# A change to a kernel

A Trainium2 kernel in Tile for eight cores. Each change is traced through the code before it is run; then its result is given, and at the end why.

## The inputs

From the reference program:

~~~python
kernel_name = 'mk_flamingo_gated_d1_seqx_r4_e72141'
~~~

The reference program's inputs, by name, type and shape, before any split over the cores:

~~~text
x: bfloat16 [8, 512, 256]
ctx_512: bfloat16 [8, 1601, 128]
g_xattn: bfloat16 [1]
g_ffn: bfloat16 [1]
L0_xattn_Wk: bfloat16 [256, 256]
L0_xattn_bk: bfloat16 [256]
L0_xattn_Wq: bfloat16 [256, 256]
L0_xattn_bq: bfloat16 [256]
L0_xattn_Wv: bfloat16 [256, 256]
L0_xattn_bv: bfloat16 [256]
L0_xattn_Wck: bfloat16 [128, 256]
L0_xattn_bck: bfloat16 [256]
L0_xattn_Wcq: bfloat16 [256, 256]
L0_xattn_bcq: bfloat16 [256]
L0_xattn_Wcv: bfloat16 [128, 256]
L0_xattn_bcv: bfloat16 [256]
L0_xattn_Wp: bfloat16 [256, 256]
L0_xattn_bp: bfloat16 [256]
L0_ffn_router_W: bfloat16 [2, 256, 6]
L0_ffn_router_b: bfloat16 [2, 6]
L0_ffn_gate_bias: bfloat16 [2, 6]
L0_ffn_exp_Wup: bfloat16 [6, 256, 256]
L0_ffn_exp_bup: bfloat16 [6, 256]
L0_ffn_exp_Wg: bfloat16 [6, 256, 256]
L0_ffn_exp_bg: bfloat16 [6, 256]
L0_ffn_exp_Wdown: bfloat16 [6, 256, 256]
L0_ffn_exp_bdown: bfloat16 [6, 256]
L0_ffn_share_Wup: bfloat16 [256, 512]
L0_ffn_share_bup: bfloat16 [512]
L0_ffn_share_Wg: bfloat16 [256, 256]
L0_ffn_share_bg: bfloat16 [256]
L0_ffn_share_Wdown: bfloat16 [256, 256]
L0_ffn_share_bdown: bfloat16 [256]
L0_ffn_norm_w: bfloat16 [2, 256]
~~~

## The kernel

This version passes the check below. Parts that the changes do not touch are left out, as marked.

~~~python
import concourse.bass as bass
from concourse import mybir
BF = mybir.dt.bfloat16
F32 = mybir.dt.float32
I32 = mybir.dt.int32
H16 = mybir.dt.float16
F32R = mybir.dt.float32r
AF = mybir.ActivationFunctionType
OP = mybir.AluOpType
AX = mybir.AxisListType
PSUM = bass.MemoryType.PSUM
T = 512
NK = 1601
NKT = 13
SAFE2 = (60.0 / 0.25) ** 2
H = 16
E = 6
def input_shard_spec():
    b = ("core_a", "core_b", "hbm")
    return {"x": (b, None, None), "ctx_512": (b, None, None)}
def kernel(tc, ins, outs):
    nc = tc.nc
    out = outs[0]
    ctxs = []
    def pool(**kw):
        c = tc.tile_pool(**kw)
        p = c.__enter__()
        ctxs.append(c)
        return p
    cst = pool(name="cst", bufs=1)
    wrk = pool(name="wrk", bufs=2)
    pp = pool(name="pp", bufs=5)
    ps_s = pool(name="ps_s", bufs=2, space=PSUM)
    ps_a = pool(name="ps_a", bufs=2, space=PSUM)
    ps_m = pool(name="ps_m", bufs=2, space=PSUM)
    def mm_tile(shape, dt=F32):
        return ps_m.tile(shape, dt, name="mm", tag="mm")
    ident = cst.tile([128, 128], BF, name="ident")
    nc.gpsimd.memset(ident[:], 0.0)
    nc.gpsimd.affine_select(out=ident[:], in_=ident[:], compare_op=OP.not_equal, fill=1.0, base=0,
                            pattern=[[-1, 128]], channel_multiplier=1)
    rows1 = cst.tile([8, 128], BF, name="rows1")
    ctx_sb = cst.tile([128, NKT, 128], BF, name="ctx_sb")
    nc.vector.memset(ctx_sb[:, 12, :], 0.0)
    identh = cst.tile([128, 128], H16, name="identh")
    nc.gpsimd.memset(identh[:], 0.0)
    nc.gpsimd.affine_select(out=identh[:], in_=identh[:], compare_op=OP.not_equal, fill=1.0, base=0,
                            pattern=[[-1, 128]], channel_multiplier=1)
    ones_r = cst.tile([1, 128], H16, name="ones_r")
    nc.vector.memset(ones_r[:], 1.0)
    zrow = cst.tile([1, 512], BF, name="zrow")
    nc.vector.memset(zrow[:], 0.0)
    blk = cst.tile([128, 8], F32, name="blk")
    nc.vector.tensor_reduce(blk[:], ident[:].rearrange("p (a b) -> p a b", b=16), op=OP.add, axis=AX.X)
    blkw = cst.tile([128, 216], BF, name="blkw")
    nc.gpsimd.memset(blkw[:], 0.0)
    ones32 = cst.tile([32, 128], BF, name="ones32")
    nc.vector.memset(ones32[:], 1.0)
    x_sb = cst.tile([128, 4, 256], BF, name="x_sb")
# ... lines 60 to 62 left out
    def load_w(name, rows=256, cols=256, eng=None):
        t = cst.tile([128, rows // 128, cols], BF, name="w_" + name)
        (eng or nc.sync).dma_start(out=t[:], in_=ins[name][:, :].rearrange("(c p) n -> p c n", p=128))
        return t
# ... lines 67 to 81 left out
    rows2 = cst.tile([34, 128], BF, name="rows2")
# ... lines 83 to 89 left out
    bprow = cst.tile([1, 256], BF, name="bprow")
    ld(out=bprow[:], in_=ins["L0_xattn_bp"][:].unsqueeze(0))
    bdn = cst.tile([8, 256], BF, name="bdn")
# ... lines 93 to 95 left out
    gts = cst.tile([128, 2], BF, name="gts")
    ld(out=gts[:, 0:1], in_=ins["g_xattn"][:].partition_broadcast(128))
    ld(out=gts[:, 1:2], in_=ins["g_ffn"][:].partition_broadcast(128))
    rbb = cst.tile([128, 2, 2, 6], BF, name="rbb")
    ld(out=rbb[:, :, 0, :], in_=ins["L0_ffn_router_b"][:, :].partition_broadcast(128))
    ld(out=rbb[:, :, 1, :], in_=ins["L0_ffn_gate_bias"][:, :].partition_broadcast(128))
    nwb = cst.tile([128, 2, 256], BF, name="nwb")
    ld(out=nwb[:], in_=ins["L0_ffn_norm_w"][:, :].partition_broadcast(128))
    rw = cst.tile([128, 2, 2, 6], BF, name="rw")
# ... lines 105 to 107 left out
    bqk = cst.tile([128, 8], F32, name="bqk")
    nc.vector.tensor_copy(bqk[:], pt[:, 0:8])
    mhalf = cst.tile([128, 2], F32, name="mhalf")
    nc.gpsimd.memset(mhalf[:], -0.5)
    def rsqrt(dst, src, n, tag):
        if tag != "m":
            nc.gpsimd.tensor_tensor(dst, src, mhalf[:, 0:n], op=OP.pow)
            return
        hb = wrk.tile([128, n], F32, name="rs_h", tag="rs_h" + tag)
        nc.vector.tensor_scalar(hb[:], src, -0.5, None, op0=OP.mult)
        i = wrk.tile([128, n], I32, name="rs_i", tag="rs_i" + tag)
        nc.vector.tensor_scalar(i[:], src.bitcast(I32), 1, None, op0=OP.logical_shift_right)
        nc.vector.tensor_scalar(i[:], i[:], -1.0, float(0x5F3759DF), op0=OP.mult, op1=OP.add)
        y = i[:].bitcast(F32)
        for it in range(2):
            t = wrk.tile([128, n], F32, name="rs_t", tag="rs_t" + tag)
            nc.vector.tensor_tensor(t[:], y, y, op=OP.mult)
            nc.vector.tensor_tensor(t[:], t[:], hb[:], op=OP.mult)
            o = dst if it == 1 else wrk.tile([128, n], F32, name="rs_y", tag="rs_y" + tag)[:]
            nc.vector.scalar_tensor_tensor(o, t[:], 1.5, y, op0=OP.add, op1=OP.mult)
            y = o
    def layernorm(dsts, srcs, tag):
        n = len(srcs)
        mv = wrk.tile([128, n, 2], F32, name="ln_mv", tag="ln_mv" + tag)
        for i in range(n):
            st = wrk.tile([128, 6], F32, name="ln_st", tag="ln_st")
            nc.vector.bn_stats(st[:], srcs[i])
            nc.vector.bn_aggr(mv[:, i, :], st[:])
        ve = wrk.tile([128, n], F32, name="ln_ve", tag="ln_ve" + tag)
        nc.vector.tensor_scalar(ve[:], mv[:, :, 1], 1e-5, None, op0=OP.add)
        r = wrk.tile([128, n], F32, name="ln_r", tag="ln_r" + tag)
        rsqrt(r[:], ve[:], n, tag)
        for i in range(n):
            nc.vector.tensor_scalar(dsts[i], srcs[i], mv[:, i, 0:1], r[:, i:i + 1], op0=OP.subtract, op1=OP.mult)
    xn = cst.tile([128, 4, 256], H16, name="xn")
    xnT = cst.tile([128, 2, T], H16, name="xnT")
    def ln_half(ch, eng):
        ts = range(2 * ch, 2 * ch + 2)
        layernorm([xn[:, t, :] for t in ts], [x_sb[:, t, :] for t in ts], "a")
        ptx = mm_tile([128, 2, 256], H16)
        for c in range(2):
            for u, t in enumerate(ts):
                nc.tensor.transpose(ptx[:, c, 128 * u:128 * u + 128], xn[:, t, 128 * c:128 * c + 128], identh[:])
        eng(xnT[:, :, 256 * ch:256 * ch + 256], ptx[:])
    ctxT = cst.tile([128, NKT * 128], BF, name="ctxT")
    def ctx_t(q, eng):
        n = 4 if q < 3 else 1
        ptx = mm_tile([128, 512], BF)
        for t in range(n):
            nc.tensor.transpose(ptx[:, 128 * t:128 * t + 128], ctx_sb[:, 4 * q + t, :], ident[:])
        eng(ctxT[:, 512 * q:512 * q + 128 * n], ptx[:, 0:128 * n])
    ctx_t(0, nc.scalar.copy)
    ln_half(0, nc.vector.tensor_copy)
    identf = cst.tile([128, 128], F32, name="identf")
    nc.gpsimd.tensor_copy(identf[:], identh[:])
    nc.gpsimd.tensor_copy(blkw[:, 104:112], blk[:])
    def vec_bias(dst, src, col):
        nc.vector.tensor_scalar(dst, src, bqk[:, col:col + 1], None, op0=OP.add)
    def act_bias(dst, src, col):
        nc.scalar.activation(dst, src, AF.Identity, bias=bqk[:, col:col + 1])
    qz = {k: [cst.tile([128, 2, 8, 256], H16, name=f"qz{k}{G}", tag=f"qz{k}{G}") for G in range(2)] for k in "sc"}
    kT = {"s": [cst.tile([128, T], H16, name=f"kT{G}") for G in range(2)],
          "c": [cst.tile([128, NKT * 128], H16, name=f"ckT{G}") for G in range(2)]}
    for G in range(2):
        nc.gpsimd.memset(kT["c"][G][:, NK:], 0.0)
    vS = cst.tile([128, 4, H, 17], H16, name="vS")
    vC = cst.tile([128, NKT, H, 17], H16, name="vC")
    nc.gpsimd.memset(vS[:, :, :, 16], 1.0)
    nc.gpsimd.memset(vC[:, :, :, 16], 1.0)
    qraw = {k: [cst.tile([128, T], H16, name=f"q{k}{G}") for G in range(2)] for k in "sc"}
    def proj_x(w, G, ch, bi, dst, evac=None):
        p = mm_tile([128, 256])
        for c in range(2):
            nc.tensor.matmul(p[:], w[:, c, 128 * G:128 * G + 128], xnT[:, c, 256 * ch:256 * ch + 256],
                             start=(c == 0), stop=(c == 1))
        (evac or vec_bias)(dst[:, 256 * ch:256 * ch + 256], p[:], bi + G)
    def proj_q(kind, G, ch, evac=None):
        w, bi = (wq, 0) if kind == "s" else (wcq, 2)
        proj_x(w, G, ch, bi, qraw[kind][G], evac)
    def mask_q(kind, G, ch, heads):
        for h in heads:
            nc.vector.tensor_scalar(qz[kind][G][:, ch, h, :], qraw[kind][G][:, 256 * ch:256 * ch + 256],
                                    blk[:, h:h + 1], None, op0=OP.mult)
    def proj_k(G, ch, evac=None):
        proj_x(wk, G, ch, 4, kT["s"][G], evac)
    def proj_ck(G, q, evac=None):
        n = 512 if q < 3 else NK - 1536
        p = mm_tile([128, 512])
        nc.tensor.matmul(p[:, 0:n], wck[:, 0, 128 * G:128 * G + 128], ctxT[:, 512 * q:512 * q + n], start=True, stop=True)
        (evac or vec_bias)(kT["c"][G][:, 512 * q:512 * q + n], p[:, 0:n], 6 + G)
    def proj_vs(ch):
        t = 2 * ch
        p = mm_tile([128, 2, 256])
        for u in range(2):
            for c in range(2):
                nc.tensor.matmul(p[:, u, :], xnT[:, c, 128 * (t + u):128 * (t + u) + 128], wv[:, c, :],
                                 start=(c == 0), stop=(c == 1))
        nc.vector.tensor_copy(vS[:, t:t + 2, :, 0:16], p[:].rearrange("p t (h d) -> p t h d", d=16))
    def proj_vc(t):
        m = min(2, NKT - t)
        p = mm_tile([128, 2, 256])
        for u in range(m):
            nc.tensor.matmul(p[:, u, :], ctxT[:, 128 * (t + u):128 * (t + u) + 128], wcv[:, 0, :], start=True, stop=True)
        nc.vector.tensor_copy(vC[:, t:t + m, :, 0:16], p[:, 0:m, :].rearrange("p t (h d) -> p t h d", d=16))
# ... lines 212 to 226 left out
    def need_pv(kind, kt):
        if kind == "c" and kt % 2 == 0:
            proj_vc(kt)
        elif kind == "s" and kt == 0:
            proj_vs(0)
    flag_i = cst.tile([1, 1], I32, name="flag_i")
    flag_v = []
    def phase_a_fill():
# ... lines 235 to 274 left out
        for i in range(npc + 2):
            if i < npc:
                sq = wrk.tile([128, 512], BF, name="sq", tag="sq", bufs=3)
# ... lines 278 to 288 left out
        nm = wrk.tile([8 * npc, 1], F32, name="nm", tag="nm", bufs=1)
        nc.vector.tensor_reduce(nm[:], pn[:], op=OP.max, axis=AX.X)
        yield
        yield
        p = mm_tile([1, 8 * npc])
        nc.tensor.matmul(p[:], nm[:], identf[0:8 * npc, 0:8 * npc], start=True, stop=True)
        yield
        row = wrk.tile([1, 14, 8], F32, name="nrow", tag="nrow", bufs=1)
        nc.vector.tensor_copy(row[:, 0:npc, :].rearrange("p a b -> p (a b)"), p[:])
        for i in (8, 10, 12):
            nc.vector.tensor_tensor(row[:, 6:8, :], row[:, 6:8, :], row[:, i:i + 2, :], op=OP.max)
        nc.vector.tensor_tensor(row[:, 0:4, :], row[:, 0:4, :], row[:, 4:8, :], op=OP.mult)
        f1 = wrk.tile([1, 2], BF, name="f1", tag="f1", bufs=1)
        f2 = wrk.tile([1, 1], F32, name="f2", tag="f2", bufs=1)
        nc.vector.tensor_reduce(f2[:], row[:, 0:4, :], op=OP.max, axis=AX.XY)
        nc.vector.tensor_scalar(f2[:], f2[:], SAFE2, None, op0=OP.is_le)
        nc.vector.tensor_scalar(f1[:, 0:1], f2[:], -1.0, 1.0, op0=OP.mult, op1=OP.add)
        nc.vector.tensor_copy(flag_i[:], f1[:, 0:1])
        yield
        yield
        yield
        with tc.high_priority():
            flag_v.append(nc.values_load(flag_i[0:1, 0:1], min_val=0, max_val=1))
        yield
    bff = cst.tile([128, 34], F32, name="bff")
    bfh = cst.tile([128, 34], F32, name="bfh")
    brow = cst.tile([1, 256], H16, name="brow")
    tg = cst.tile([128, 2], F32, name="tg")
    rwf = cst.tile([128, 2, 2, 6], F32, name="rwf")
    def ffn_prep():
        pt = mm_tile([128, 64], BF)
        nc.tensor.transpose(pt[:, 0:34], rows2[:], ident[0:34, 0:34])
        nc.vector.tensor_copy(bff[:], pt[:, 0:34])
        nc.vector.tensor_scalar(bfh[:], bff[:], 0.5, None, op0=OP.mult)
        yield
        bvs = cst.tile([128, 2], H16, name="bvs")
        nc.vector.tensor_tensor(bvs[:], bff[:, 30:32], bff[:, 32:34], op=OP.add)
        pb = mm_tile([1, 256])
        for c in range(2):
            nc.tensor.matmul(pb[:], bvs[:, c:c + 1], wp[:, c, :], start=(c == 0), stop=(c == 1))
        nc.vector.tensor_tensor(brow[:], pb[:], bprow[:], op=OP.add)
        yield
        nc.scalar.activation(tg[:], gts[:], AF.Tanh)
        nc.gpsimd.tensor_copy(rwf[:], rw[:])
        yield
    def tile_r(name, cols=256):
        return cst.tile([128, 2, cols], F32R, name="w_" + name)
    def load_r(t, name, e=None):
        src = ins[name][:, :] if e is None else ins[name][e, :, :]
        nc.gpsimd.tensor_copy(t[0:1, 0, 0:1], kT["c"][0][0:1, 0:1])
        nc.gpsimd.dma_start(out=t[:], in_=src.rearrange("(c p) n -> p c n", p=128))
    swup = tile_r("swup", 512)
    swg = tile_r("swg")
# ... lines 342 to 344 left out
    for n in ("Wup", "Wg", "Wdown"):
        ew[n] = [cst.tile([128, 2, 256], F32R, name=f"e{n}{e}") for e in range(E)]
    sel = cst.tile([8, 8, 128], H16, name="sel")
    def weight_loads():
        load_r(swup, "L0_ffn_share_Wup")
        yield
        load_r(swg, "L0_ffn_share_Wg")
        yield
        load_r(swd, "L0_ffn_share_Wdown")
        yield
        for e in range(E):
            for n in ("Wup", "Wg", "Wdown"):
                load_r(ew[n][e], "L0_ffn_exp_" + n, e)
                yield
            if e == 0:
                nc.gpsimd.tensor_scalar(swdh[:], swd[:].bitcast(F32), 0.5, None, op0=OP.mult)
                nc.gpsimd.memset(sel[:], 0.0)
                nc.gpsimd.affine_select(out=sel[:], in_=sel[:], compare_op=OP.not_equal, fill=1.0, base=0,
                                        pattern=[[-1, 8], [0, 128]], channel_multiplier=1)
                yield
    every = cst.tile([128, 8, 512], BF, name="every")
    def attention(chs, ys, mT=None, first=False, last_acc=None, deferred=None):
        W, nt = 256, 2
# ... lines 368 to 380 left out
        def scores(i):
# ... lines 382 to 384 left out
            sc = ps_s.tile([128, 4, 256], F32, name="sc", tag="sc")
# ... lines 386 to 390 left out
            else:
                for j in range(4):
                    r = 16 * (kind == "c") + 4 * g + j
                    mrow = wrk.tile([32, 256], BF, name="mrow", tag="mrow")
# ... lines 395 to 398 left out
        def exps(i):
            ch, g, b0, b1, kind, kt, qs, w = items[i]
            q0 = 256 * ch
            sc = scs.pop(i)
            p = pp.tile([128, 4, 256], BF, name="p", tag="p")
            nc.scalar.activation(p[:, :, 0:w], sc[:, :, 0:w], AF.Exp, scale=0.25)
            if kind == "s" and kt * 128 >= q0:
                nc.gpsimd.affine_select(out=p[:, :, 0:128], in_=p[:, :, 0:128],
                                        pattern=[[0, 4], [1, 128]], base=0, channel_multiplier=-1,
                                        compare_op=OP.is_ge, fill=0.0)
            return p
        def pv(i, p):
# ... lines 411 to 414 left out
            elif b0:
                at = ps_a.tile([128, 512], F32, name="acc", tag="acc")
# ... lines 417 to 419 left out
            if b0:
                nc.tensor.matmul(at[:, 0:ncol], zrow[:, 0:128], zrow[:, 0:ncol],
                                 start=True, stop=False, skip_group_check=True)
            acc = at[:, 0:ncol].rearrange("p (a b c d) -> p a b c d", a=nt, b=2, c=4)
            rows = 65 if (kind == "c" and kt == 12) else 128
            v = vS if kind == "s" else vC
            for j in range(4):
                for u in range(w // 128):
                    qt = (qs - q0) // 128 + u
                    nc.tensor.matmul(acc[:, qt, 0 if kind == "s" else 1, j, :],
                                     p[0:rows, j, 128 * u:128 * u + 128],
                                     v[0:rows, kt, 4 * g + j, :],
                                     start=False, stop=False, skip_group_check=True)
            y = ys[ch]
            def finish():
                rc = wrk.tile([128, nt * 8], F32, name="rc", tag="rc")
                af = acc.rearrange("p a b c d -> p (a b c) d")
                nc.vector.reciprocal(rc[:], af[:, :, 16])
                ym = wrk.tile([128, nt, 2, 64], F32, name="ym", tag="ym")
                nc.vector.tensor_tensor(ym[:].rearrange("p a b (c d) -> p (a b c) d", d=16), af[:, :, 0:16],
                                        rc[:].unsqueeze(2).to_broadcast([128, nt * 8, 16]), op=OP.mult)
                nc.gpsimd.tensor_tensor(y[:, :, 64 * g:64 * g + 64], ym[:, :, 0, :], ym[:, :, 1, :], op=OP.add)
            if b1:
                if ch == 1 and g == 3:
                    if deferred is not None:
                        deferred.extend([finish, at])
                else:
                    finish()
        def prep(fn, i):
            if first and 0 <= i < n0:
                fn(items[i][4], items[i][5])
# ... lines 451 to 467 left out
    def row_max():
        mT = cst.tile([32, T], BF, name="mT")
        for qt in range(4):
            m = wrk.tile([128, 32], F32, name="mx", tag="mx", bufs=1)
            for h in range(16):
                G = h // 8
                lq = {k: qz[k][G][:, qt // 2, h % 8, 128 * (qt % 2):128 * (qt % 2) + 128] for k in "sc"}
                n = 128 * qt + 128
                sc = ps_s.tile([128, 4, 256], F32, name="sc", tag="sc")
                s1 = sc[:].rearrange("p a b -> p (a b)")
                nc.tensor.matmul(s1[:, 0:n], lq["s"], kT["s"][G][:, 0:n], start=True, stop=True)
                st = wrk.tile([128, 512], F32, name="mst", tag="yz", bufs=1)
                nc.vector.tensor_copy(st[:, 0:n], s1[:, 0:n])
                nc.gpsimd.affine_select(out=st[:, n - 128:n], in_=st[:, n - 128:n], pattern=[[-1, 128]], base=0,
                                        channel_multiplier=1, compare_op=OP.is_ge, fill=-3.0e38)
                nc.vector.tensor_reduce(m[:, h:h + 1], st[:, 0:n], op=OP.max, axis=AX.X)
                mc = wrk.tile([128, 4], F32, name="mxc", tag="mxc")
                for q in range(4):
                    nq = 512 if q < 3 else NK - 1536
                    if q % 2 == 0:
                        sc = ps_s.tile([128, 4, 256], F32, name="sc", tag="sc")
                        s1 = sc[:].rearrange("p a b -> p (a b)")
                    o = 512 * (q % 2)
                    nc.tensor.matmul(s1[:, o:o + nq], lq["c"], kT["c"][G][:, 512 * q:512 * q + nq], start=True, stop=True)
                    nc.vector.tensor_reduce(mc[:, q:q + 1], s1[:, o:o + nq], op=OP.max, axis=AX.X)
                nc.vector.tensor_reduce(m[:, 16 + h:17 + h], mc[:], op=OP.max, axis=AX.X)
            mb = wrk.tile([128, 32], BF, name="mxb", tag="mxb", bufs=1)
            nc.vector.tensor_scalar(mb[:], m[:], -1.0, None, op0=OP.mult)
            pm = mm_tile([32, 128], BF)
            nc.tensor.transpose(pm[:], mb[:], ident[:])
            nc.vector.tensor_copy(mT[:, 128 * qt:128 * qt + 128], pm[:])
        return mT
    def attn_post(q0, y, res, tail):
        W, nt = 256, 2
        yT = wrk.tile([128, 2, W], H16, name="yT", tag="yT")
        pty = mm_tile([128, 2, W], H16)
        for u in range(nt):
            for c in range(2):
                nc.tensor.transpose(pty[:, c, 128 * u:128 * u + 128], y[:, u, 128 * c:128 * c + 128], identh[:])
        nc.vector.tensor_copy(yT[:], pty[:])
        yield
        yield
        x1 = wrk.tile([128, nt, 256], F32, name="x1", tag="x1")
        for u in range(nt):
            po = mm_tile([128, 256])
            for c in range(2):
                nc.tensor.matmul(po[:], yT[:, c, 128 * u:128 * u + 128], wp[:, c, :], start=(c == 0), stop=False)
            nc.tensor.matmul(po[:], ones_r[:], brow[:], start=False, stop=True)
            nc.vector.scalar_tensor_tensor(x1[:, u, :], po[:], tg[:, 0:1], x_sb[:, q0 // 128 + u, :],
                                           op0=OP.mult, op1=OP.add)
        yield
        xf = wrk.tile([128, nt, 256], F32, name="xf", tag="xf")
        layernorm([xf[:, u, :] for u in range(nt)], [x1[:, u, :] for u in range(nt)], "b" if tail else "m")
        res.append((x1, xf))
        for _ in range(4):
            yield
    def to_T(xf, W):
        nt = W // 128
        xfT = wrk.tile([128, 2, W], F32, name="xfT", tag="xfT", bufs=1)
        xfR = wrk.tile([128, 2, W], F32R, name="xfR", tag="xfR", bufs=1)
        ptx = mm_tile([128, 2, W])
        for u in range(nt):
            for c in range(2):
                nc.tensor.transpose(ptx[:, c, 128 * u:128 * u + 128], xf[:, u, 128 * c:128 * c + 128], identf[:])
        nc.vector.tensor_copy(xfR[:], ptx[:])
        nc.scalar.copy(xfT[:], ptx[:])
        return xfT, xfR
    def ffn(x1, xf, q0, W, ob, tail):
        nt = W // 128
        for j in range(2):
            hbs, hws, pgts, avs = {}, {}, {}, {}
            wT = wrk.tile([8, W], H16, name="wT", tag="wT")
            wB = wrk.tile([128, E, W], H16, name="wB", tag="wB", bufs=1)
            wb = wrk.tile([128, nt, 8], H16, name="wb", tag="wb")
            xfT, xfR = to_T(xf, W)
            z = ps_a.tile([128, nt, 256], F32, name="z", tag="acc")
            nc.tensor.matmul(z[:].rearrange("p a b -> p (a b)"), zrow[:, 0:128], zrow[:, 0:nt * 256],
                             start=True, stop=False, skip_group_check=True)
            yield
            yield
            def router():
                pg = mm_tile([128, nt, 8])
                for u in range(nt):
                    for c in range(2):
                        nc.tensor.matmul(pg[:, u, 0:6], xfT[:, c, 128 * u:128 * u + 128], rwf[:, j, c, :],
                                         start=(c == 0), stop=(c == 1))
                gb = wrk.tile([128, nt, 2, 8], F32, name="gb", tag="gb")
                nc.vector.memset(gb[:, :, :, 6:8], -1e30)
                nc.vector.tensor_tensor(gb[:, :, 0, 0:6], pg[:, :, 0:6],
                                        rbb[:, j, 0, :].unsqueeze(1).to_broadcast([128, nt, 6]), op=OP.add)
                nc.vector.tensor_tensor(gb[:, :, 1, 0:6], gb[:, :, 0, 0:6],
                                        rbb[:, j, 1, :].unsqueeze(1).to_broadcast([128, nt, 6]), op=OP.add)
                m8 = wrk.tile([128, nt, 8], F32, name="m8", tag="m8")
                selw = wrk.tile([128, nt, 6], F32, name="selw", tag="selw")
                gm = wrk.tile([128, nt, 6], F32, name="gm", tag="gm")
                sm = wrk.tile([128, nt], F32, name="sm", tag="sm")
                for u in range(nt):
                    nc.vector.max(m8[:, u, :], gb[:, u, 1, :])
                for u in range(nt):
                    nc.vector.tensor_scalar(selw[:, u, :], gb[:, u, 1, 0:6], m8[:, u, 1:2], 0.5, op0=OP.is_ge, op1=OP.mult)
                nc.vector.tensor_tensor(gm[:], selw[:], gb[:, :, 0, 0:6], op=OP.mult)
                nc.vector.tensor_reduce(sm[:], gm[:], op=OP.add, axis=AX.X)
                nc.vector.tensor_tensor(gm[:], gb[:, :, 0, 0:6], sm[:].unsqueeze(2).to_broadcast([128, nt, 6]), op=OP.subtract)
                nc.scalar.activation(gm[:], gm[:], AF.Tanh)
                nc.vector.scalar_tensor_tensor(wb[:, :, 0:6], gm[:], 1.0, selw[:], op0=OP.add, op1=OP.mult)
                nc.vector.memset(wb[:, :, 6:8], 1.0)
            def router_t():
                ptw = mm_tile([8, W], H16)
                for u in range(nt):
                    nc.tensor.transpose(ptw[:, 128 * u:128 * u + 128], wb[:, u, :], identh[:])
                nc.vector.tensor_copy(wT[:], ptw[:])
            def spread(e):
                pw = mm_tile([128, 2, W])
                for u in range(2):
                    nc.tensor.matmul(pw[:, u, :], sel[:, e + u, :], wT[:], start=True, stop=True)
                if tail:
                    nc.scalar.copy(wB[:, e:e + 2, :], pw[:])
                else:
                    nc.vector.tensor_scalar(wB[:, e:e + 2, :], pw[:], 0.5, None, op0=OP.mult)
            def bias_down():
                for u in range(nt):
                    nc.tensor.matmul(z[:, u, :], wT[:, 128 * u:128 * u + 128], bdn[:], start=False, stop=False,
                                     skip_group_check=True)
            def wsel(e):
                if e < E:
                    return (lambda hc, ic: ew["Wup"][e][:, hc, 128 * ic:128 * ic + 128],
                            lambda ic, jc: ew["Wg"][e][:, ic, 128 * jc:128 * jc + 128],
                            lambda ic: ew["Wdown"][e][:, ic, :], 2 * e, 12 + 2 * e)
                q = e - E
                return (lambda hc, ic: swup[:, hc, 256 * q + 128 * ic:256 * q + 128 * ic + 128],
                        lambda ic, jc: swg[:, ic, 128 * jc:128 * jc + 128],
                        lambda ic: (swd if tail else swdh)[:, ic, :], 24 + 2 * q, 28)
            def up_(e):
                up, gw, dn, bu, bg = wsel(e)
                if tail:
                    sct = ps_s.tile([128, 4, 256], F32, name="sc", tag="sc")
                    ph = sct[:, 0:2, :]
                    pgts[e] = sct[:, 2:4, :]
                else:
                    ph = mm_tile([128, 2, W])[:]
                for ic in range(2):
                    for hc in range(2):
                        nc.tensor.matmul(ph[:, ic, :], up(hc, ic), xfR[:, hc, :], start=(hc == 0), stop=(hc == 1))
                hb = wrk.tile([128, 2, W], F32R, name="hb", tag="hb", bufs=3)
                for ic in range(2):
                    if tail and (e >= E or ic == 1):
                        nc.scalar.activation(hb[:, ic, :], ph[:, ic, :], AF.Identity, bias=bff[:, bu + ic:bu + ic + 1])
                    else:
                        nc.vector.tensor_scalar(hb[:, ic, :], ph[:, ic, :], bff[:, bu + ic:bu + ic + 1], None, op0=OP.add)
                hbs[e] = hb
                if e < E:
                    hw = wrk.tile([128, 2, W], F32, name="gh", tag="gh", bufs=3)
                    nc.gpsimd.tensor_tensor(hw[:], hb[:].bitcast(F32), wB[:, e, :].unsqueeze(1).to_broadcast([128, 2, W]),
                                            op=OP.mult)
                    hws[e] = hw
            def gate_(e):
                up, gw, dn, bu, bg = wsel(e)
                hb = hbs.pop(e)
                pgt = pgts.pop(e) if tail else mm_tile([128, 2, W])[:]
                for jc in range(2):
                    for ic in range(2):
                        nc.tensor.matmul(pgt[:, jc, :], gw(ic, jc), hb[:, ic, :], start=(ic == 0), stop=(ic == 1))
                sg = wrk.tile([128, 2, W], F32, name="sg", tag="sg", bufs=2)
                av = wrk.tile([128, 2, W], F32R, name="av", tag="av", bufs=3)
                if tail:
                    for jc in range(2):
                        nc.scalar.activation(sg[:, jc, :], pgt[:, jc, :], AF.Silu, bias=bff[:, bg + jc:bg + jc + 1])
                    nc.vector.tensor_tensor(av[:], sg[:], hws.pop(e)[:] if e < E else hb[:].bitcast(F32), op=OP.mult)
                else:
                    hw = hws.pop(e) if e < E else wrk.tile([128, 2, W], F32, name="gh", tag="gh", bufs=3)
                    hsrc = hw[:] if e < E else hb[:].bitcast(F32)
                    for jc in range(2):
                        nc.scalar.activation(sg[:, jc, :], pgt[:, jc, :], AF.Tanh, bias=bfh[:, bg + jc:bg + jc + 1], scale=0.5)
                        nc.vector.scalar_tensor_tensor(hw[:, jc, :], pgt[:, jc, :], bff[:, bg + jc:bg + jc + 1],
                                                       hsrc[:, jc, :], op0=OP.add, op1=OP.mult)
                    nc.vector.scalar_tensor_tensor(av[:], sg[:], 1.0, hw[:], op0=OP.add, op1=OP.mult)
                avs[e] = av
            def down_(e):
                up, gw, dn, bu, bg = wsel(e)
                av = avs.pop(e)
                for u in range(nt):
                    for ic in range(2):
                        nc.tensor.matmul(z[:, u, :], av[:, ic, 128 * u:128 * u + 128], dn(ic), start=False,
                                         stop=False, skip_group_check=True)
            plan = ("U6 R U7 G6 - G7 W D6 - P0 D7 U0 P2 U1 G0 P4 U2 G1 - D0 U3 G2 D1 U4 G3 D2 U5 G4 D3 - G5 D4 B - D5"
                    if tail else
                    "U6 R - G6 U7 - - G7 - W P0 D6 U0 P2 - U1 G0 D7 P4 U2 G1 - D0 U3 G2 - D1 U4 G3 - D2 U5 G4 - D3 G5 - B D4 - - D5")
            for op in plan.split():
                n = int(op[1:]) if len(op) > 1 else 0
                {"U": lambda: up_(n), "G": lambda: gate_(n), "D": lambda: down_(n), "R": router, "W": router_t,
                 "P": lambda: spread(n), "B": bias_down, "-": lambda: None}[op[0]]()
                yield
            yz = wrk.tile([128, nt, 256], F32, name="yz", tag="yz", bufs=1)
            mv = wrk.tile([128, nt, 2], F32, name="rm_mv", tag="rm_mv")
            for u in range(nt):
                nc.vector.tensor_tensor(yz[:, u, :], z[:, u, :], xf[:, u, :], op=OP.add)
                st = wrk.tile([128, 6], F32, name="rm_st", tag="rm_st")
                nc.vector.bn_stats(st[:], yz[:, u, :])
                nc.vector.bn_aggr(mv[:, u, :], st[:])
            ms = wrk.tile([128, nt], F32, name="ms", tag="ms")
            nc.vector.tensor_tensor(ms[:], mv[:, :, 0], mv[:, :, 0], op=OP.mult)
            nc.vector.scalar_tensor_tensor(ms[:], ms[:], 1e-6, mv[:, :, 1], op0=OP.add, op1=OP.add)
            r = wrk.tile([128, nt], F32, name="rm_r", tag="rm_r")
            rsqrt(r[:], ms[:], nt, "c" if tail else "m")
            xf = wrk.tile([128, nt, 256], F32, name="xf2", tag=f"xf2{j}", bufs=1)
            for u in range(nt):
                nc.vector.scalar_tensor_tensor(xf[:, u, :], yz[:, u, :], r[:, u:u + 1], nwb[:, j, :],
                                               op0=OP.mult, op1=OP.mult)
            for _ in range(5):
                yield
        for u in range(nt):
            nc.vector.scalar_tensor_tensor(ob[:, 256 * u:256 * u + 256], xf[:, u, :], tg[:, 1:2], x1[:, u, :],
                                           op0=OP.mult, op1=OP.add)
    def gather(ob, q0, W):
        nt = W // 128
        ev = (cst.tile([128, 8, 512], BF, name="every0", tag="qzc0") if q0 == 0 else every)[:]
        with tc.collective(replica_groups=[list(range(8))], shared_outs=[ev], sems=1) as cc:
            (recv,) = cc.sems
            cc.remote_dma_broadcast_einops(ev, ob[:], remote_sem=recv, repeat="R p f -> S p R f")
            cc.wait_inc(recv, 16, acquire=[ev])
        for b in range(8):
            nc.sync.dma_start(out=out[b, q0:q0 + W, :].rearrange("(u p) c -> p u c", p=128),
                              in_=ev[:, b, :].rearrange("p (u c) -> p u c", c=256))
    def weave(main, *fills):
        fills = [[g, ratio, -ratio * start] for g, ratio, start in fills]
        for _ in main:
            for f in fills:
                if f[0] is None:
                    continue
                f[2] += f[1]
                while f[2] >= 1.0 and f[0] is not None:
                    f[2] -= 1.0
                    try:
                        next(f[0])
                    except StopIteration:
                        f[0] = None
        for f in fills:
            if f[0] is not None:
                for _ in f[0]:
                    pass
    def chain(*gs):
        for g in gs:
            yield from g
    r = []
    obs = [cst.tile([128, 512], BF, name=f"ob{i}") for i in range(2)]
    y0 = cst.tile([128, 2, 256], H16, name="y0")
    y1 = cst.tile([128, 2, 256], H16, name="y1")
    def post_ffn():
        yield
        yield from attn_post(0, y0, r, False)
        yield from ffn(r[0][0], r[0][1], 0, 256, obs[0], False)
    PE, POOL = mybir.EngineType.PE, mybir.EngineType.Pool
    fin = []
    ys = [y0, y1]
    with tc.manual_schedule(engines={PE}):
        weave(attention([0, 1], ys, first=True, deferred=fin), (ffn_prep(), 0.2, 30), (phase_a_fill(), 0.8, 6),
              (weight_loads(), 0.6, 3), (post_ffn(), 1.7, 61))
    with tc.If(flag_v[0] > 0, preferred_fallthrough_block=True):
        mT = row_max()
        for _ in attention([0], ys, mT):
            pass
        rs = []
        for _ in attn_post(0, y0, rs, True):
            pass
        for _ in ffn(rs[0][0], rs[0][1], 0, 256, obs[0], True):
            pass
        for _ in attention([1], ys, mT, last_acc=fin[1]):
            pass
    warm = wrk.tile([128, 1], F32, name="warm", tag="warm", bufs=1)
    nc.scalar.activation(warm[:], tg[:, 0:1], AF.Silu)
    with tc.manual_schedule(engines={POOL}):
        fin[0]()
        for _ in attn_post(256, y1, r, True):
            pass
        for i, _ in enumerate(ffn(r[1][0], r[1][1], 256, 256, obs[1], True)):
            if i == 36:
                gather(obs[0], 0, 256)
    gather(obs[1], 256, 256)
    for c in reversed(ctxs):
        c.__exit__(None, None, None)
~~~

## The check

Each version is built for the chip and then run in the instruction-level simulator with its race detector on. The run must end, and the outputs must be finite and agree with the reference within bounds. A version can fail by a data race, a semaphore race, a deadlock, NaN or inf, wrong values, a read of memory that it has not written, or a refusal by the build. The simulator fills memory that was never written with NaN and refuses most reads of bytes that still belong to an earlier tile. Tile gives a tile its slot at its first write; tiles of one tag take their slots in the order in which the code first writes them, while other ready work may be reordered; a deadlock over slots is found when the kernel is built.

## Change 1, to the kernel above

~~~diff
--- before.py
+++ after.py
@@ -48,6 +48,8 @@
                             pattern=[[-1, 128]], channel_multiplier=1)
     ones_r = cst.tile([1, 128], H16, name="ones_r")
     nc.vector.memset(ones_r[:], 1.0)
+    zfull = cst.tile([128, 512], BF, name="zfull")
+    nc.gpsimd.memset(zfull[:], 0.0)
     zrow = cst.tile([1, 512], BF, name="zrow")
     nc.vector.memset(zrow[:], 0.0)
     blk = cst.tile([128, 8], F32, name="blk")
@@ -126,7 +128,7 @@
             o = dst if it == 1 else wrk.tile([128, n], F32, name="rs_y", tag="rs_y" + tag)[:]
             nc.vector.scalar_tensor_tensor(o, t[:], 1.5, y, op0=OP.add, op1=OP.mult)
             y = o
-    def layernorm(dsts, srcs, tag):
+    def layernorm(dsts, srcs, tag, zero=None):
         n = len(srcs)
         mv = wrk.tile([128, n, 2], F32, name="ln_mv", tag="ln_mv" + tag)
         for i in range(n):
@@ -134,7 +136,10 @@
             nc.vector.bn_stats(st[:], srcs[i])
             nc.vector.bn_aggr(mv[:, i, :], st[:])
         ve = wrk.tile([128, n], F32, name="ln_ve", tag="ln_ve" + tag)
-        nc.vector.tensor_scalar(ve[:], mv[:, :, 1], 1e-5, None, op0=OP.add)
+        if zero is None:
+            nc.vector.tensor_scalar(ve[:], mv[:, :, 1], 1e-5, None, op0=OP.add)
+        else:
+            nc.vector.tensor_scalar(ve[:], mv[:, :, 1], 1e-5, zero, op0=OP.add, op1=OP.add)
         r = wrk.tile([128, n], F32, name="ln_r", tag="ln_r" + tag)
         rsqrt(r[:], ve[:], n, tag)
         for i in range(n):
@@ -307,19 +312,22 @@
         yield
         yield
         yield
-        with tc.high_priority():
+        ET = mybir.EngineType
+        with tc.manual_schedule(engines={ET.PE, ET.DVE, ET.Activation}):
             flag_v.append(nc.values_load(flag_i[0:1, 0:1], min_val=0, max_val=1))
+            nc.vector.tensor_copy(rwf[:], rw[:])
+            nc.scalar.activation(bfh[:], bff[:], AF.Copy, scale=0.5)
         yield
     bff = cst.tile([128, 34], F32, name="bff")
     bfh = cst.tile([128, 34], F32, name="bfh")
     brow = cst.tile([1, 256], H16, name="brow")
     tg = cst.tile([128, 2], F32, name="tg")
-    rwf = cst.tile([128, 2, 2, 6], F32, name="rwf")
+    rwf = cst.tile([128, 2, 2, 6], F32R, name="rwf")
     def ffn_prep():
         pt = mm_tile([128, 64], BF)
         nc.tensor.transpose(pt[:, 0:34], rows2[:], ident[0:34, 0:34])
         nc.vector.tensor_copy(bff[:], pt[:, 0:34])
-        nc.vector.tensor_scalar(bfh[:], bff[:], 0.5, None, op0=OP.mult)
+        nc.scalar.activation(tg[:], gts[:], AF.Tanh)
         yield
         bvs = cst.tile([128, 2], H16, name="bvs")
         nc.vector.tensor_tensor(bvs[:], bff[:, 30:32], bff[:, 32:34], op=OP.add)
@@ -327,9 +335,6 @@
         for c in range(2):
             nc.tensor.matmul(pb[:], bvs[:, c:c + 1], wp[:, c, :], start=(c == 0), stop=(c == 1))
         nc.vector.tensor_tensor(brow[:], pb[:], bprow[:], op=OP.add)
-        yield
-        nc.scalar.activation(tg[:], gts[:], AF.Tanh)
-        nc.gpsimd.tensor_copy(rwf[:], rw[:])
         yield
     def tile_r(name, cols=256):
         return cst.tile([128, 2, cols], F32R, name="w_" + name)
@@ -434,10 +439,12 @@
             def finish():
                 rc = wrk.tile([128, nt * 8], F32, name="rc", tag="rc")
                 af = acc.rearrange("p a b c d -> p (a b c) d")
-                nc.vector.reciprocal(rc[:], af[:, :, 16])
+                with tc.high_priority():
+                    nc.vector.reciprocal(rc[:], af[:, :, 16])
                 ym = wrk.tile([128, nt, 2, 64], F32, name="ym", tag="ym")
-                nc.vector.tensor_tensor(ym[:].rearrange("p a b (c d) -> p (a b c) d", d=16), af[:, :, 0:16],
-                                        rc[:].unsqueeze(2).to_broadcast([128, nt * 8, 16]), op=OP.mult)
+                with tc.high_priority():
+                    nc.vector.tensor_tensor(ym[:].rearrange("p a b (c d) -> p (a b c) d", d=16), af[:, :, 0:16],
+                                            rc[:].unsqueeze(2).to_broadcast([128, nt * 8, 16]), op=OP.mult)
                 nc.gpsimd.tensor_tensor(y[:, :, 64 * g:64 * g + 64], ym[:, :, 0, :], ym[:, :, 1, :], op=OP.add)
             if b1:
                 if ch == 1 and g == 3:
@@ -497,7 +504,7 @@
             nc.tensor.transpose(pm[:], mb[:], ident[:])
             nc.vector.tensor_copy(mT[:, 128 * qt:128 * qt + 128], pm[:])
         return mT
-    def attn_post(q0, y, res, tail):
+    def attn_post(q0, y, res, tail, zero=None):
         W, nt = 256, 2
         yT = wrk.tile([128, 2, W], H16, name="yT", tag="yT")
         pty = mm_tile([128, 2, W], H16)
@@ -517,20 +524,20 @@
                                            op0=OP.mult, op1=OP.add)
         yield
         xf = wrk.tile([128, nt, 256], F32, name="xf", tag="xf")
-        layernorm([xf[:, u, :] for u in range(nt)], [x1[:, u, :] for u in range(nt)], "b" if tail else "m")
+        layernorm([xf[:, u, :] for u in range(nt)], [x1[:, u, :] for u in range(nt)], "b" if tail else "m", zero)
         res.append((x1, xf))
         for _ in range(4):
             yield
     def to_T(xf, W):
         nt = W // 128
-        xfT = wrk.tile([128, 2, W], F32, name="xfT", tag="xfT", bufs=1)
+        xfT = wrk.tile([128, 2, W], F32R, name="xfT", tag="xfT", bufs=1)
         xfR = wrk.tile([128, 2, W], F32R, name="xfR", tag="xfR", bufs=1)
         ptx = mm_tile([128, 2, W])
         for u in range(nt):
             for c in range(2):
                 nc.tensor.transpose(ptx[:, c, 128 * u:128 * u + 128], xf[:, u, 128 * c:128 * c + 128], identf[:])
         nc.vector.tensor_copy(xfR[:], ptx[:])
-        nc.scalar.copy(xfT[:], ptx[:])
+        nc.vector.tensor_tensor(xfT[:], ptx[:], xfR[:].bitcast(F32), op=OP.subtract)
         return xfT, xfR
     def ffn(x1, xf, q0, W, ob, tail):
         nt = W // 128
@@ -539,18 +546,24 @@
             wT = wrk.tile([8, W], H16, name="wT", tag="wT")
             wB = wrk.tile([128, E, W], H16, name="wB", tag="wB", bufs=1)
             wb = wrk.tile([128, nt, 8], H16, name="wb", tag="wb")
-            xfT, xfR = to_T(xf, W)
             z = ps_a.tile([128, nt, 256], F32, name="z", tag="acc")
             nc.tensor.matmul(z[:].rearrange("p a b -> p (a b)"), zrow[:, 0:128], zrow[:, 0:nt * 256],
                              start=True, stop=False, skip_group_check=True)
+            if tail:
+                for _ in range(12):
+                    nc.tensor.matmul(z[:].rearrange("p a b -> p (a b)"), zfull[:, 0:128], zfull[:], start=False, stop=False,
+                                     skip_group_check=True)
+            xfT, xfR = to_T(xf, W)
+            yield
             yield
             yield
             def router():
                 pg = mm_tile([128, nt, 8])
                 for u in range(nt):
-                    for c in range(2):
-                        nc.tensor.matmul(pg[:, u, 0:6], xfT[:, c, 128 * u:128 * u + 128], rwf[:, j, c, :],
-                                         start=(c == 0), stop=(c == 1))
+                    for i in range(4):
+                        xs, c = (xfR, xfT)[i // 2], i % 2
+                        nc.tensor.matmul(pg[:, u, 0:6], xs[:, c, 128 * u:128 * u + 128], rwf[:, j, c, :],
+                                         start=(i == 0), stop=(i == 3))
                 gb = wrk.tile([128, nt, 2, 8], F32, name="gb", tag="gb")
                 nc.vector.memset(gb[:, :, :, 6:8], -1e30)
                 nc.vector.tensor_tensor(gb[:, :, 0, 0:6], pg[:, :, 0:6],
@@ -600,26 +613,27 @@
             def up_(e):
                 up, gw, dn, bu, bg = wsel(e)
                 if tail:
-                    sct = ps_s.tile([128, 4, 256], F32, name="sc", tag="sc")
-                    ph = sct[:, 0:2, :]
-                    pgts[e] = sct[:, 2:4, :]
-                else:
-                    ph = mm_tile([128, 2, W])[:]
+                    if e % 2 == 0:
+                        sct = ps_s.tile([128, 4, 256], F32, name="sc", tag="sc")
+                        pgts[e], pgts[e + 1] = sct[:, 0:2, :], sct[:, 2:4, :]
+                ph = mm_tile([128, 2, W])[:]
                 for ic in range(2):
                     for hc in range(2):
                         nc.tensor.matmul(ph[:, ic, :], up(hc, ic), xfR[:, hc, :], start=(hc == 0), stop=(hc == 1))
-                hb = wrk.tile([128, 2, W], F32R, name="hb", tag="hb", bufs=3)
+                hb = wrk.tile([128, 2, W], F32R, name="hb", tag="hb", bufs=4)
                 for ic in range(2):
                     if tail and (e >= E or ic == 1):
                         nc.scalar.activation(hb[:, ic, :], ph[:, ic, :], AF.Identity, bias=bff[:, bu + ic:bu + ic + 1])
                     else:
                         nc.vector.tensor_scalar(hb[:, ic, :], ph[:, ic, :], bff[:, bu + ic:bu + ic + 1], None, op0=OP.add)
                 hbs[e] = hb
-                if e < E:
-                    hw = wrk.tile([128, 2, W], F32, name="gh", tag="gh", bufs=3)
-                    nc.gpsimd.tensor_tensor(hw[:], hb[:].bitcast(F32), wB[:, e, :].unsqueeze(1).to_broadcast([128, 2, W]),
-                                            op=OP.mult)
-                    hws[e] = hw
+            def hw_(e):
+                hb = hbs[e]
+                hw = (pp.tile([128, 2, W], F32, name="hw", tag="p") if tail else
+                      wrk.tile([128, 2, W], F32, name="gh", tag="gh", bufs=2))
+                nc.gpsimd.tensor_tensor(hw[:], hb[:].bitcast(F32), wB[:, e, :].unsqueeze(1).to_broadcast([128, 2, W]),
+                                        op=OP.mult)
+                hws[e] = hw
             def gate_(e):
                 up, gw, dn, bu, bg = wsel(e)
                 hb = hbs.pop(e)
@@ -627,14 +641,15 @@
                 for jc in range(2):
                     for ic in range(2):
                         nc.tensor.matmul(pgt[:, jc, :], gw(ic, jc), hb[:, ic, :], start=(ic == 0), stop=(ic == 1))
-                sg = wrk.tile([128, 2, W], F32, name="sg", tag="sg", bufs=2)
+                sg = (pp.tile([128, 2, W], F32, name="sgt", tag="p") if tail else
+                      wrk.tile([128, 2, W], F32, name="sg", tag="sg", bufs=2))
                 av = wrk.tile([128, 2, W], F32R, name="av", tag="av", bufs=3)
                 if tail:
                     for jc in range(2):
                         nc.scalar.activation(sg[:, jc, :], pgt[:, jc, :], AF.Silu, bias=bff[:, bg + jc:bg + jc + 1])
                     nc.vector.tensor_tensor(av[:], sg[:], hws.pop(e)[:] if e < E else hb[:].bitcast(F32), op=OP.mult)
                 else:
-                    hw = hws.pop(e) if e < E else wrk.tile([128, 2, W], F32, name="gh", tag="gh", bufs=3)
+                    hw = hws.pop(e) if e < E else wrk.tile([128, 2, W], F32, name="gh", tag="gh", bufs=2)
                     hsrc = hw[:] if e < E else hb[:].bitcast(F32)
                     for jc in range(2):
                         nc.scalar.activation(sg[:, jc, :], pgt[:, jc, :], AF.Tanh, bias=bfh[:, bg + jc:bg + jc + 1], scale=0.5)
@@ -649,14 +664,17 @@
                     for ic in range(2):
                         nc.tensor.matmul(z[:, u, :], av[:, ic, 128 * u:128 * u + 128], dn(ic), start=False,
                                          stop=False, skip_group_check=True)
-            plan = ("U6 R U7 G6 - G7 W D6 - P0 D7 U0 P2 U1 G0 P4 U2 G1 - D0 U3 G2 D1 U4 G3 D2 U5 G4 D3 - G5 D4 B - D5"
-                    if tail else
-                    "U6 R - G6 U7 - - G7 - W P0 D6 U0 P2 - U1 G0 D7 P4 U2 G1 - D0 U3 G2 - D1 U4 G3 - D2 U5 G4 - D3 G5 - B D4 - - D5")
+            plan = ("X X X U6 U7 R G6 G7 X X U0 D6 W D7 P0 H0 P2 U1 H1 P4 G0 U2 H2 G1 U3 H3 D0 G2 U4 H4 D1 G3 U5 H5 D2 G4 D3 G5 D4 B D5" if tail else
+                    "U6 R - G6 U7 - - G7 - W P0 D6 U0 H0 P2 - U1 H1 D7 G0 P4 U2 H2 G1 - U3 H3 D0 G2 - U4 H4 D1 G3 - U5 H5 D2 G4 - D3 G5 - B D4 - - - D5")
+            zb = z[:].rearrange("p a b -> p (a b)")
+            def warm_():
+                nc.tensor.matmul(zb, zfull[:, 0:128], zfull[:], start=False, stop=False, skip_group_check=True)
             for op in plan.split():
                 n = int(op[1:]) if len(op) > 1 else 0
                 {"U": lambda: up_(n), "G": lambda: gate_(n), "D": lambda: down_(n), "R": router, "W": router_t,
-                 "P": lambda: spread(n), "B": bias_down, "-": lambda: None}[op[0]]()
-                yield
+                 "P": lambda: spread(n), "B": bias_down, "X": warm_, "H": lambda: hw_(n), "-": lambda: None}[op[0]]()
+                if op[0] != "H":
+                    yield
             yz = wrk.tile([128, nt, 256], F32, name="yz", tag="yz", bufs=1)
             mv = wrk.tile([128, nt, 2], F32, name="rm_mv", tag="rm_mv")
             for u in range(nt):
@@ -673,7 +691,7 @@
             for u in range(nt):
                 nc.vector.scalar_tensor_tensor(xf[:, u, :], yz[:, u, :], r[:, u:u + 1], nwb[:, j, :],
                                                op0=OP.mult, op1=OP.mult)
-            for _ in range(5):
+            for _ in range(7):
                 yield
         for u in range(nt):
             nc.vector.scalar_tensor_tensor(ob[:, 256 * u:256 * u + 256], xf[:, u, :], tg[:, 1:2], x1[:, u, :],
@@ -721,7 +739,7 @@
     ys = [y0, y1]
     with tc.manual_schedule(engines={PE}):
         weave(attention([0, 1], ys, first=True, deferred=fin), (ffn_prep(), 0.2, 30), (phase_a_fill(), 0.8, 6),
-              (weight_loads(), 0.6, 3), (post_ffn(), 1.7, 61))
+              (weight_loads(), 0.6, 3), (post_ffn(), 1.8, 61))
     with tc.If(flag_v[0] > 0, preferred_fallthrough_block=True):
         mT = row_max()
         for _ in attention([0], ys, mT):
@@ -734,13 +752,13 @@
         for _ in attention([1], ys, mT, last_acc=fin[1]):
             pass
     warm = wrk.tile([128, 1], F32, name="warm", tag="warm", bufs=1)
-    nc.scalar.activation(warm[:], tg[:, 0:1], AF.Silu)
-    with tc.manual_schedule(engines={POOL}):
+    nc.scalar.activation(warm[:], zfull[:, 0:1], AF.Silu)
+    with tc.manual_schedule(engines={PE, POOL}):
         fin[0]()
-        for _ in attn_post(256, y1, r, True):
+        for _ in attn_post(256, y1, r, True, warm[:, 0:1]):
             pass
         for i, _ in enumerate(ffn(r[1][0], r[1][1], 256, 256, obs[1], True)):
-            if i == 36:
+            if i == 46:
                 gather(obs[0], 0, 256)
     gather(obs[1], 256, 256)
     for c in reversed(ctxs):
~~~

### Trace

1. The hunks, in order.
- `zfull` [128,512] BF: 1 KiB per partition, zeroed on gpsimd.
- `layernorm` and `attn_post` gain `zero`, a second scalar of one add.
- The flag load moves from `high_priority` into `manual_schedule({PE, DVE, Activation})`, joined by the writers of `rwf` and `bfh`; `rwf` becomes F32R.
- `ffn_prep`: `tg` moves up, its `bfh` and `rwf` writes go, one yield fewer.
- `finish`: two DVE instructions gain priority.
- `to_T`: `xfT` becomes an F32R residual. `ffn`: `z` starts before the transposes, 12 zero matmuls in the tail, one more yield.
- Router: four matmuls per token tile.
- `up_`: every `ph` in tag `mm`, one `sc` tile per expert pair, `hb` bufs 4, `hw_` split off.
- `hw` and `sg` in the tail take `pp` tag `p`; `gh` bufs drops to 2.
- New plans with X and H, 7 yields at the end, ratio 1.8, `warm` from `zfull`, PE and POOL manual in the tail, gather at 46.

2. `zfull`: the memset covers [128,512] before any read. As an operand it gives K=128, M=128, N=512 into `z`, which is 2·256·4 = 2048 bytes, one bank. The first matmul on `z` has `start=True` and covers all 512 columns and 128 partitions, so the bits are set everywhere. The X matmuls with `start=False` add exact zeros. Harmless.

3. `zero`: `warm` is Silu of `zfull[:, 0:1]`, that is Silu(0) = 0, written before `attn_post(256, ...)`. It is a [128,1] F32 pointer scalar beside an immediate, and the Trainium skill's vector page allows a scalar operand to be either. The variance is unchanged; the call inside the `If` passes None.

4. Router arithmetic. Is `xfT` still enough? `xfR` is the rounded x, and `xfT = ptx - xfR` is the remainder, itself rounded. The matmuls i=0,1 use `xfR` and i=2,3 use `xfT`, both against `rwf[:, j, c, :]` with c = i % 2; hence (xfR+xfT)·rw. `rw` is BF, so copying it to F32R should lose nothing. The subtract has one PSUM input and one SBUF input, which is legal. Both matmul operands are F32R, written as F32R by DVE. The u=0 group is closed before u=1 starts in the bank; clearing bits leaves u=0's data. This agrees with the old product closely.

5. Who writes `rwf`, `bfh` and `tg` before they are read? `tg` is now written at the first `ffn_prep` next: 0.2·(k-30) ≥ 1 gives step 35, before `attn_post` at about step 63. `bff` is written in that same next. `bfh` and `rwf` are now written near the end of `phase_a_fill`, whose middle is left out. Its n-th next comes near step 6 + 1.25n. The first `rwf` read is `router` in `post_ffn`: one yield, then 7 in `attn_post`, 3 in `ffn`, 1 for U6, so the 13th next, 13/1.8 = 7.2, step 69. The flag block must therefore be among about the first 50 nexts. The visible ending takes roughly 16 loop trips if each yields, plus six or so; the hidden part may take about 28. For `bff`, step 35 requires n ≥ 23, which the 16 trips, the trailing yields and the projections make plausible. The deciding yields are left out, so this stays a residual risk, not a finding.

6. Nested `manual_schedule`: the inner block names PE, DVE and Activation. Its instructions depend on `flag_i`, `rw` and `bff`, all from earlier code; none depends on a later instruction. No cycle follows from the printed lines.

7. `post_ffn` at ratio 1.8: at step 62 the total is 1.8, one next; at step 63 it is 3.6, three nexts. At 1.7 the totals 1.7 and 3.4 give the same one and three, so `attn_post` reads `y0` at the same step as before.

8. `ps_a`, two slots. `z` now comes before the transposes on PE. In the weave, the live tiles are at most the current `at` and `z`; a next `at` needs `finish` of the previous one, which needs only matmuls already issued. Second-round `z` needs the `yz` reads of the first, which follow D5. In the tail, `fin[0]()` comes first in code and frees the deferred `at`; PE is in code order and nothing it waits for lies behind it. No cycle.

9. `ps_s` in the tail: `sct` is made at even e and stored in `pgts[e]` and `pgts[e+1]`. First writes are at G6, G0, G2, G4. G2 needs the slot of (6,7), whose readers follow G6 and G7, both earlier; G4 needs the slot of (0,1), earlier too. Each half is 2·256·4 = 2048 bytes, its own bank. U6 precedes U7 in the plan, so key 7 exists.

10. `hb`, four slots. Tail U order 6,7,0,1,2,3,4,5: U2 needs `hb` 6 free (G6, and `av` reads it), U3 needs 7, U4 needs 0 (H0, G0), U5 needs 1 (H1, G1). All precede in the plan. The other plan gives: U2 after G6, U3 after G7, U4 after H0 and G0, U5 after G1. Closed.

11. `gh` with two slots, non-tail: first writes G6, G7, H0, H1, H2, H3, H4, H5. H0 needs G6's `av`; H1 needs G7's. H2 follows G0, H3 follows G1, H4 follows G2, H5 follows G3. Each release comes earlier in code.

12. Tag `p`, five slots of 4·256·2 = 2048 bytes; `hw` and `sgt` are 2·256·4 = 2048. Tail order: sg6, sg7, hw0, hw1, sg0, hw2, sg1, hw3, sg2. The sixth needs sg6 (`av` 6), the eighth needs hw0 (`av` 0 after G0), the ninth sg0 (`av` 0 too). `av` with three slots: G1 needs D6, G2 D7, G3 D0, G4 D1, G5 D2; all earlier. POOL in code order meets H0..H5, each after its U, and no H waits on later POOL work.

13. H reads `wB[:, e, :]`: P0 writes 0,1 before H0; P2 precedes H2; P4 precedes H4, in both plans. `hbs[e]` is popped only in G, always after H. B follows W. All D0–D7 appear once.

14. Gather: a tail round yields 3 + 35 + 7 = 45 times, so i=46 is reached in the second round of about 90. `obs[0]` is complete by then, and each core reaches it.

15. Space: +1024 for `zfull`, +2048 for `hb`, -2048 for `gh`: net 1 KiB. The total cannot be formed here.

16. Forecast: no fault appears on the printed lines. The riskiest new access is the `router` read of `rwf`, which depends on `nc.vector.tensor_copy(rwf[:], rw[:])` being traced before step 69; the visible counts favour it. The slot orders close, so a pass is expected.

Verdict before the run: it passes the check (chance of passing: 77 in 100).

### Result

The version passed the check.

## Why change 1 passed

A near version read memory that it had not written, or went out of bounds:

~~~text
concourse.bass_interp.WorkerFailure: Worker process crashed during simulation: 1 (exit code 1), 2 (exit code 1), 3 (exit code 1), 4 (exit code 1), 5 (exit code 1), 6 (exit code 1), 7 (exit code 1), 8 (exit code 1)
Worker 1 raised RuntimeError: Attempt to read data for sbuf tensor wB_8387 (id: 1282) accessed memory that's potentially conflicting with
- wB_2240 (line 547, id: 290)
~~~

From that version to this one:

~~~diff
--- before.py
+++ after.py
@@ -628,10 +628,11 @@
                         nc.vector.tensor_scalar(hb[:, ic, :], ph[:, ic, :], bff[:, bu + ic:bu + ic + 1], None, op0=OP.add)
                 hbs[e] = hb
-                if e < E:
-                    hw = (pp.tile([128, 2, W], F32, name="hw", tag="p") if tail else
-                          wrk.tile([128, 2, W], F32, name="gh", tag="gh", bufs=2))
-                    nc.gpsimd.tensor_tensor(hw[:], hb[:].bitcast(F32), wB[:, e, :].unsqueeze(1).to_broadcast([128, 2, W]),
-                                            op=OP.mult)
-                    hws[e] = hw
+            def hw_(e):
+                hb = hbs[e]
+                hw = (pp.tile([128, 2, W], F32, name="hw", tag="p") if tail else
+                      wrk.tile([128, 2, W], F32, name="gh", tag="gh", bufs=2))
+                nc.gpsimd.tensor_tensor(hw[:], hb[:].bitcast(F32), wB[:, e, :].unsqueeze(1).to_broadcast([128, 2, W]),
+                                        op=OP.mult)
+                hws[e] = hw
             def gate_(e):
                 up, gw, dn, bu, bg = wsel(e)
@@ -664,6 +665,6 @@
                         nc.tensor.matmul(z[:, u, :], av[:, ic, 128 * u:128 * u + 128], dn(ic), start=False,
                                          stop=False, skip_group_check=True)
-            plan = ("X X X U6 U7 R G6 G7 X X U0 D6 W D7 P0 P2 U1 P4 G0 U2 G1 U3 D0 G2 U4 D1 G3 U5 D2 G4 D3 G5 D4 B D5" if tail else
-                    "U6 R - G6 U7 - - G7 - W P0 D6 U0 P2 - U1 D7 G0 P4 U2 G1 - U3 D0 G2 - U4 D1 G3 - U5 D2 G4 - D3 G5 - B D4 - - - D5")
+            plan = ("X X X U6 U7 R G6 G7 X X U0 D6 W D7 P0 H0 P2 U1 H1 P4 G0 U2 H2 G1 U3 H3 D0 G2 U4 H4 D1 G3 U5 H5 D2 G4 D3 G5 D4 B D5" if tail else
+                    "U6 R - G6 U7 - - G7 - W P0 D6 U0 H0 P2 - U1 H1 D7 G0 P4 U2 H2 G1 - U3 H3 D0 G2 - U4 H4 D1 G3 - U5 H5 D2 G4 - D3 G5 - B D4 - - - D5")
             zb = z[:].rearrange("p a b -> p (a b)")
             def warm_():
@@ -672,6 +673,7 @@
                 n = int(op[1:]) if len(op) > 1 else 0
                 {"U": lambda: up_(n), "G": lambda: gate_(n), "D": lambda: down_(n), "R": router, "W": router_t,
-                 "P": lambda: spread(n), "B": bias_down, "X": warm_, "-": lambda: None}[op[0]]()
-                yield
+                 "P": lambda: spread(n), "B": bias_down, "X": warm_, "H": lambda: hw_(n), "-": lambda: None}[op[0]]()
+                if op[0] != "H":
+                    yield
             yz = wrk.tile([128, nt, 256], F32, name="yz", tag="yz", bufs=1)
             mv = wrk.tile([128, nt, 2], F32, name="rm_mv", tag="rm_mv")
~~~

The near version broke at the read of `wB[:, e, :]` in the Pool multiply that forms `hw`. `wB` has `bufs=1`, so each FFN round's tile takes the slot of the last one, and only `spread` fills it.

In the near version that multiply stood in `up_`. Its tail plan ran U0 before P0 ("U0 D6 W D7 P0"; the other plan's "P0 D6 U0 P2" was fine for expert 0), so in the tail expert 0's multiply was traced before any write of the new `wB`. The tile then had no slot of its own, and the read met bytes of an earlier tile, as the message says: `wB_8387` "potentially conflicting with" `wB_2240`. The message names tiles, not the op; that the read is the tail's follows from the code, since only this multiply reads `wB` and only the tail plan ran it before the first `spread`.

Here `hw_` is a separate op, and both plans put H after its spread: "P0 H0 P2 U1 H1 P4 G0 U2 H2". P0 writes experts 0 and 1, P2 writes 2 and 3, P4 writes 4 and 5. Each H also precedes its G, which pops `hbs` and `hws`. The rule, that a tile gets its slot at its first write and most reads of bytes that still belong to an earlier tile are refused, comes from the check's text and the message.

On a chip. No chip run of this version is shown, and a pass in the simulator leaves that open.

The trace in hindsight. The forecast was right. Step 13 decided it: P0, P2 and P4 precede the H ops that read their pairs of experts.

Step 2 stands: "K=128, M=128, N=512 into `z`, which is 2·256·4 = 2048 bytes" recounts correctly. Step 10 stands in "U2 needs `hb` 6 free (G6, and `av` reads it)": the shared experts' `av` does read `hb`. 

Step 5 rested on left-out yields in `phase_a_fill` for `rwf` and `bfh`; the pass settles that doubt for this build. Step 6's reading of the nested `manual_schedule` and step 15's unformed space total are settled likewise. Step 16 named `rwf` as riskiest, while the near version broke at `wB`.

To carry over. When a plan string reorders ops over a `bufs=1` tile, check for each reader in every plan that the op filling its slice comes earlier in the string.
